# Attention block: max turning and folded bias moved to split fp32r matmuls, with a new score-tile schedule for units 1 to 3

A Trainium2 kernel in raw Bass, reviewed for correctness before it was run.

## The reference

~~~python
import numpy as np
import jax
import jax.numpy as jnp
def _softmax(x, axis=-1):
    return jax.nn.softmax(x, axis=axis)
def _gelu(x):
    return jax.nn.gelu(x, approximate=True)
def _silu(x):
    return jax.nn.silu(x)
def _sigmoid(x):
    return jax.nn.sigmoid(x)
def _layernorm(x, axis=-1, eps=1e-5):
    m = jnp.mean(x, axis=axis, keepdims=True)
    v = jnp.var(x, axis=axis, keepdims=True)
    return (x - m) / jnp.sqrt(v + eps)
def _scatter_add(tgt, idx, src, axis=0):
    return tgt.at[idx].add(src)
def _segment_sum(src, seg, n):
    return jax.ops.segment_sum(src, seg, n)
kernel_name = 'mk_conv_seq_d1_conv_nhwc512_4b5a4b'
def setup_inputs(seed: int = 0):
    np.random.seed(seed)
    _w = jnp.asarray
    def _rec_inputs():
        import jax
        import jax.numpy as jnp
        _gk = jax.random.key(seed)
        x = 7.22e-05 + 1 * jax.random.normal(jax.random.fold_in(_gk, 1), (8, 32, 64, 512), jnp.float32)
        return x
    x = _rec_inputs()
    def _L0_conv_setup():
        import jax, jax.numpy as jnp
        import numpy as np
        IN_DIM = 512
        REDUCED = IN_DIM // 8
        B, C, H, W = (8, 32, 64, IN_DIM)
        key = jax.random.key(seed)
        ks = jax.random.split(key, 9)
        s_in = 1.0 / np.sqrt(IN_DIM)
        inp = {'x': jax.random.normal(ks[0], (B, C, H, W), dtype=jnp.float32), 'wq': jax.random.uniform(ks[1], (IN_DIM, REDUCED), jnp.float32, -s_in, s_in), 'bq': jax.random.uniform(ks[2], (REDUCED,), jnp.float32, -s_in, s_in), 'wk': jax.random.uniform(ks[3], (IN_DIM, REDUCED), jnp.float32, -s_in, s_in), 'bk': jax.random.uniform(ks[4], (REDUCED,), jnp.float32, -s_in, s_in), 'wv': jax.random.uniform(ks[5], (IN_DIM, IN_DIM), jnp.float32, -s_in, s_in), 'bv': jax.random.uniform(ks[6], (IN_DIM,), jnp.float32, -s_in, s_in), 'wo': jax.random.uniform(ks[7], (IN_DIM, IN_DIM), jnp.float32, -s_in, s_in), 'bo': jax.random.uniform(ks[8], (IN_DIM,), jnp.float32, -s_in, s_in)}
        return inp
    _L0_conv_all = _L0_conv_setup()
    _L0_conv_in = {k: v for k, v in _L0_conv_all.items() if k in ('wq', 'bq', 'wk', 'bk', 'wv', 'bv', 'wo', 'bo', )}
    del _L0_conv_all
    return {
        "x": x,
        "L0_conv_wq": _L0_conv_in["wq"],
        "L0_conv_bq": _L0_conv_in["bq"],
        "L0_conv_wk": _L0_conv_in["wk"],
        "L0_conv_bk": _L0_conv_in["bk"],
        "L0_conv_wv": _L0_conv_in["wv"],
        "L0_conv_bv": _L0_conv_in["bv"],
        "L0_conv_wo": _L0_conv_in["wo"],
        "L0_conv_bo": _L0_conv_in["bo"],
    }
def reference(x, L0_conv_wq, L0_conv_bq, L0_conv_wk, L0_conv_bk, L0_conv_wv, L0_conv_bv, L0_conv_wo, L0_conv_bo):
    import jax
    import jax.numpy as jnp
    def _L0_conv_ref(x, wq, bq, wk, bk, wv, bv, wo, bo):
        import jax, jax.numpy as jnp
        import numpy as np
        IN_DIM = 512
        REDUCED = IN_DIM // 8
        B, C, H, W = (8, 32, 64, IN_DIM)
        b, c, h, w = x.shape
        n = c * h
        q = (x @ wq + bq).reshape(b, n, REDUCED)
        k = (x @ wk + bk).reshape(b, n, REDUCED)
        v = (x @ wv + bv).reshape(b, n, w)
        energy = jnp.einsum('bnr,bmr->bnm', q, k)
        attn = jax.nn.softmax(energy, axis=-1)
        out = jnp.einsum('bnm,bmd->bnd', attn, v).reshape(b, c, h, w)
        out = out @ wo + bo
        return out + x
    def _gn(v, G=32, eps=1e-5):
        B_, H_, W_, C_ = v.shape
        g = v.reshape(B_, H_, W_, G, C_ // G)
        m = jnp.mean(g, axis=(1, 2, 4), keepdims=True)
        s = jnp.var(g, axis=(1, 2, 4), keepdims=True)
        return ((g - m) / jnp.sqrt(s + eps)).reshape(v.shape)
    def _ln_c(v, eps=1e-6):
        m = jnp.mean(v, axis=-1, keepdims=True)
        s = jnp.var(v, axis=-1, keepdims=True)
        return (v - m) / jnp.sqrt(s + eps)
    def _ln_t(v, eps=1e-5):
        m = jnp.mean(v, axis=-1, keepdims=True)
        s = jnp.var(v, axis=-1, keepdims=True)
        return (v - m) / jnp.sqrt(s + eps)
    def _to_tokens(v):
        B_, H_, W_, C_ = v.shape
        return v.reshape(B_, H_ * W_, C_)
    def _from_tokens(t, like):
        return t.reshape(like.shape)
    x = _L0_conv_ref(x, L0_conv_wq, L0_conv_bq, L0_conv_wk, L0_conv_bk, L0_conv_wv, L0_conv_bv, L0_conv_wo, L0_conv_bo)
    return x
_drawn_inputs = setup_inputs
def setup_inputs(seed=0):
    import zlib
    import numpy as np
    out = dict(_drawn_inputs(seed))
    spreads = {}
    factors = {'L0_conv_bq': 7.045, 'L0_conv_bk': 8.0, 'L0_conv_bv': 3.793}
    for name, (base, spread) in spreads.items():
        noise = np.random.default_rng([zlib.crc32(name.encode()), seed]).standard_normal(out[name].shape)
        drawn = base * np.exp(spread * noise) if base else spread * noise
        out[name] = jnp.asarray(drawn.astype(out[name].dtype))
    for name, factor in factors.items():
        out[name] = (out[name] * factor).astype(out[name].dtype)
    return out
~~~

## The kernel before

This version passed the check below.

~~~python
import concourse.bass as bass
from concourse import mybir
from contextlib import ExitStack
def attention_block(nc, x, xT, wkq, bkq_dram, wvT, bv, wo, bo, out):
    fp32 = mybir.dt.float32
    fp32r = mybir.dt.float32r
    ALU = mybir.AluOpType
    ACT = mybir.ActivationFunctionType
    AX = mybir.AxisListType
    P = 128
    B, N, D = x.shape
    R = wkq.shape[1] // 2
    KT = D // P
    NT = N // P
    CH = 512
    NU = N // CH
    TPU = CH // P
    LAST = NU - 1
    XC = 256
    NX = N // XC
    TPX = XC // P
    KH = KT // 2
    LATE = NT - TPU
    FREES = TPU + NT
    ACT_KEPT = NT + LAST * LATE
    SUMS = NT - 1
    assert 2 * R == P and NU * CH == N and KT * P == D and D == CH
    x_v = x.rearrange("b (c p t) d -> b c p t d", c=NU, p=P)
    out_v = out.rearrange("b (c p t) d -> (b c) p t d", c=NU, p=P)
    xT_v = xT.rearrange("b c p (k n) -> (b c) p k n", k=KT)
    SCORES_P1 = [(), (), (0,), (1,), (2, 3), (4,), (5, 6), (7,), (8,), (9,), (10,), (11,), (12, 13), (14, 15),
                 (), ()]
    SCORES_P2 = [(0,), (1,), (2, 12), (3,), (4, 13), (5,), (6, 14), (7,), (8, 15), (9,), (10,), (11,),
                 (), (), (), ()]
    ORDER_P2 = [t for tiles in SCORES_P2 for t in tiles]
    TURN_AT = 12
    X_AT = {4: (0, 0), 5: (0, 1), 8: (1, 0), 9: (1, 1)}
    KQ_AT = 10
    with ExitStack() as ctx:
        def sb(name, shape, dt):
            return ctx.enter_context(nc.sbuf_tensor(name, shape, dt))
        def pb(name):
            return ctx.enter_context(nc.psum_tensor(name, [P, 512], fp32))
        def sem(name):
            return ctx.enter_context(nc.semaphore(name))
        xnat = sb("xnat", [P, 2 * TPU, D], fp32)
        xt_in = sb("xt_in", [P, KT, XC], fp32)
        xt_hi = [sb(f"xt_hi{i}", [P, KT, XC], fp32r) for i in range(2)]
        xt_lo = [sb(f"xt_lo{i}", [P, KT, XC], fp32r) for i in range(2)]
        v_hi = sb("v_hi", [P, NT, D], fp32r)
        v_lo = sb("v_lo", [P, NT, D], fp32r)
        k_hl = sb("k_hl", [P, N], fp32r)
        q_hh = sb("q_hh", [P, N], fp32r)
        q_ll = sb("q_ll", [P, N], fp32r)
        w_hi = sb("w_hi", [P, KT, D], fp32r)
        w_lo = sb("w_lo", [P, KT, D], fp32r)
        wkq_hi = sb("wkq_hi", [P, KT, P], fp32r)
        wkq_lo = sb("wkq_lo", [P, KT, P], fp32r)
        ring = sb("ring", [P, NT + TPU, CH], fp32)
        prob = [sb(f"prob{i}", [P, CH], fp32) for i in range(2)]
        prob_hi = [sb(f"prob_hi{i}", [P, CH], fp32r) for i in range(2)]
        prob_lo = [sb(f"prob_lo{i}", [P, CH], fp32r) for i in range(2)]
        key_sum = sb("key_sum", [P, CH], fp32)
        key_max = sb("key_max", [P, CH], fp32)
        neg_row = sb("neg_row", [P, CH], fp32)
        bias_row = sb("bias_row", [P, D], fp32)
        ident = sb("ident", [P, P], fp32)
        ones = sb("ones", [P, P], fp32)
        bkq = sb("bkq", [P, 1], fp32)
        bv_col = sb("bv_col", [P, KT], fp32)
        neg_max = sb("neg_max", [P, TPU], fp32)
        inv_sum = sb("inv_sum", [P, TPU], fp32)
        wkq_in = prob[0][:, :].rearrange("p (t n) -> p t n", t=KT)
        bo_row = key_sum[0:1, :]
        w_in = ring[:, 0:2 * KT, :]
        wvwo_hi = v_hi[:, 0:2 * KT, :]
        wvwo_lo = v_lo[:, 0:2 * KT, :]
        o_ps = [pb(f"o_ps{i}") for i in range(TPU)]
        s_ps = [pb(f"s_ps{i}") for i in range(2)]
        max_ps = pb("max_ps")
        sum_ps = pb("sum_ps")
        kq_ps = [max_ps, sum_ps]
        s_w_in = [sem(f"s_w_in{k}") for k in range(KT)]
        s_b_in = sem("s_b_in")
        s_wkq_in = sem("s_wkq_in")
        s_xt_in = sem("s_xt_in")
        s_x_in = [sem(f"s_x_in{c}") for c in range(NU)]
        s_stored = [sem(f"s_stored{c}") for c in range(NU)]
        s_ident = sem("s_ident")
        s_wvwo_hi = sem("s_wvwo_hi")
        s_wvwo_lo = sem("s_wvwo_lo")
        s_w_ps = sem("s_w_ps")
        s_w_hi = sem("s_w_hi")
        s_wkq_hi = sem("s_wkq_hi")
        s_wkq_lo = sem("s_wkq_lo")
        s_bias_ps = sem("s_bias_ps")
        s_bias = sem("s_bias")
        s_xt_hi = sem("s_xt_hi")
        s_xt_lo = sem("s_xt_lo")
        s_kq_ps = sem("s_kq_ps")
        s_kq_hi = sem("s_kq_hi")
        s_kq_lo = sem("s_kq_lo")
        s_v_ps = sem("s_v_ps")
        s_v_hi = sem("s_v_hi")
        s_v_lo = sem("s_v_lo")
        s_s_ps = sem("s_s_ps")
        s_s_act = sem("s_s_act")
        s_s_dve = sem("s_s_dve")
        s_key_max = sem("s_key_max")
        s_max_ps = sem("s_max_ps")
        s_neg_max = sem("s_neg_max")
        s_row_ps = sem("s_row_ps")
        s_row = sem("s_row")
        s_less = sem("s_less")
        s_prob_hi = sem("s_prob_hi")
        s_prob = sem("s_prob")
        s_prob_lo = sem("s_prob_lo")
        s_key_sum = sem("s_key_sum")
        s_xbias = sem("s_xbias")
        s_weighed = sem("s_weighed")
        s_sum_ps = sem("s_sum_ps")
        s_inv = sem("s_inv")
        s_o_ps = sem("s_o_ps")
        s_o_free = sem("s_o_free")
        block = ctx.enter_context(nc.Block())
        def read(ap):
            return ap.bitcast(fp32)
        def unit_cols(u):
            return bass.ds(u * CH, CH)
        def place(u, t):
            if t < LATE:
                return ring[:, t, :]
            return ring[:, bass.ds(t + (u % 2) * TPU, 1), :].rearrange("p a n -> p (a n)")
        def tiles(b, u):
            return b * (NU * NT) + u * NT
        def sums(b, u):
            return b * (NU * SUMS) + u * SUMS
        def kept(b, u):
            return b * ACT_KEPT + NT + (u - 1) * LATE
        def frees(b, u):
            return TPU + b * FREES + TPU + u * TPU
        @block.sync
        def _(sp):
            def load_xT(b, c):
                n = b * NX + c if isinstance(b, int) else sp.snap(b * NX + c)
                sp.wait_ge(s_xt_lo, b * (2 * NX) + 2 * c)
                sp.dma_start(xt_in[:, :, :], xT_v[n]).then_inc(s_xt_in, 16)
            def xnat_unit(c):
                return xnat[:, c % 2 * TPU:(c % 2 + 1) * TPU, :]
            for k in range(KT):
                for i, w in enumerate((wvT, wo)):
                    sp.dma_start(w_in[:, 2 * k + i, :], w[k * P:(k + 1) * P, :]).then_inc(s_w_in[k], 16)
            sp.dma_start(wkq_in, wkq.rearrange("(t p) r -> p t r", p=P)).then_inc(s_wkq_in, 16)
            sp.dma_start(bkq[:, :], bkq_dram.rearrange("(r a) -> r a", a=1)).then_inc(s_wkq_in, 16)
            sp.dma_start(xt_in[:, :, :], xT_v[0]).then_inc(s_xt_in, 16)
            for t in range(KT):
                sp.dma_start(bv_col[:, t:t + 1],
                             bv[t * P:(t + 1) * P].rearrange("(r a) -> r a", a=1)).then_inc(s_b_in, 16)
            sp.dma_start(bo_row, bo.rearrange("(a n) -> a n", a=1)).then_inc(s_b_in, 16)
            for c in range(1, 3):
                load_xT(0, c)
            for c in range(2):
                sp.dma_start(xnat_unit(c), x_v[0, c]).then_inc(s_x_in[c], 16)
            def store(b, c):
                n = b * NU + c if isinstance(b, int) else sp.snap(b * NU + c)
                sp.wait_ge(s_o_free, frees(b, c + 1))
                sp.dma_start(out_v[n], xnat_unit(c)).then_inc(s_stored[c], 16)
            def load(b, c, after):
                sp.wait_ge(s_stored[(c - 2) % NU], after * 16 + 16)
                sp.dma_start(xnat_unit(c), x_v[b, c]).then_inc(s_x_in[c], 16)
            def batch(b, last_batch):
                for c in range(3, NX):
                    load_xT(b, c)
                if not last_batch:
                    load_xT(b + 1, 0)
                store(b, 0)
                load(b, 2, b)
                store(b, 1)
                load(b, 3, b)
                store(b, 2)
                if last_batch:
                    return
                load(b + 1, 0, b)
                load_xT(b + 1, 1)
                load_xT(b + 1, 2)
                store(b, 3)
                load(b + 1, 1, b)
            with sp.Fori(0, B - 1) as b:
                batch(b, False)
            batch(B - 1, True)
            for j in range(TPU):
                sp.wait_ge(s_o_free, frees(B - 1, LAST) + j + 1)
                sp.dma_start(out_v[B * NU - 1, :, j, :], xnat[:, LAST % 2 * TPU + j, :]).then_inc(s_stored[LAST], 16)
            for c in range(NU):
                sp.wait_ge(s_stored[c], 16 * B if c < LAST else 16 * (B - 1 + TPU))
        @block.gpsimd
        def _(pool):
            nc.gpsimd.memset(ident[:, :], 0.0).then_inc(s_ident, 1)
            nc.gpsimd.memset(ones[:, :], 1.0).then_inc(s_ident, 1)
            pool.wait_ge(s_ident, 2)
            nc.gpsimd.affine_select(out=ident[:, :], in_=ident[:, :], compare_op=ALU.not_equal, fill=1.0,
                                    base=0, pattern=[[-1, P]], channel_multiplier=1).then_inc(s_ident, 1)
            pool.wait_ge(s_bias, 1)
            def add_keys(b, u, m):
                if m > 1:
                    pool.wait_ge(s_key_sum, sums(b, u) + m - 1)
                pool.wait_ge(s_prob, tiles(b, u) + m + 1)
                before = prob[0] if m == 1 else key_sum
                nc.gpsimd.tensor_tensor(key_sum[:, :], before[:, :], prob[m % 2][:, :],
                                        ALU.add).then_inc(s_key_sum, 1)
            def add_bias(b, u, j):
                if j == 0:
                    pool.wait_ge(s_x_in[u], b * 16 + 16)
                tile = xnat[:, u % 2 * TPU + j, :]
                nc.gpsimd.tensor_tensor(tile, tile, bias_row[:, :], ALU.add).then_inc(s_xbias, 1)
            with pool.Fori(0, B) as b:
                for u in range(NU):
                    for m in range(1, NT):
                        add_keys(b, u, m)
                        if m % 3 == 2 and m // 3 < TPU:
                            add_bias(b, u, m // 3)
        @block.scalar
        def _(act):
            for k in range(KT):
                act.wait_ge(s_w_in[k], 32)
                nc.scalar.copy(wvwo_hi[:, 2 * k:2 * k + 2, :], w_in[:, 2 * k:2 * k + 2, :]).then_inc(s_wvwo_hi, 1)
            act.wait_ge(s_wkq_in, 32)
            nc.scalar.copy(wkq_hi[:, :, :], wkq_in).then_inc(s_wkq_hi, 1)
            def x_high(b, c, h):
                if h == 0:
                    act.wait_ge(s_xt_in, b * 16 * NX + 16 * c + 16)
                ks = slice(h * KH, (h + 1) * KH)
                nc.scalar.copy(xt_hi[c % 2][:, ks, :], xt_in[:, ks, :]).then_inc(s_xt_hi, 1)
            def kq_high(b, c):
                s = slice(c * XC, (c + 1) * XC)
                act.wait_ge(s_kq_ps, b * NX + c + 1)
                for dst, src in ((k_hl[0:R, s], 0), (q_hh[R:P, s], R), (q_hh[0:R, s], R)):
                    nc.scalar.activation(dst, kq_ps[c % 2][src:src + R, 0:XC], ACT.Identity,
                                         bias=bkq[src:src + R, :]).then_inc(s_kq_hi, 1)
            def v_high(b, t):
                act.wait_ge(s_v_ps, b * NT + t + 1)
                nc.scalar.copy(v_hi[:, t, :], o_ps[t % TPU][:, :]).then_inc(s_v_hi, 1)
            def keep_scores(b, u, k, t):
                if u is not FIRST:
                    act.wait_ge(s_less, tiles(b, u - 1) + t + 1)
                act.wait_ge(s_s_ps, tiles(b, u) + k + 1)
                nc.scalar.copy(ring[:, t, :], s_ps[k % 2][:, :]).then_inc(s_s_act, 1)
            def exps(b, u, m):
                n = tiles(b, u) + m
                if m >= 2 or (m == 0 and u is not FIRST):
                    act.wait_ge(s_weighed, sums(b, u) + max(m - 1, 0))
                elif m == 1 and u is not FIRST:
                    act.wait_ge(s_o_ps, b * NT + u * TPU)
                act.wait_ge(s_less, n + 1)
                nc.scalar.activation(prob_hi[m % 2][:, :], prob[m % 2][:, :], ACT.Exp).then_inc(s_prob_hi, 1)
                nc.scalar.activation(prob[m % 2][:, :], prob[m % 2][:, :], ACT.Exp).then_inc(s_prob, 1)
            FIRST = 0
            for h in range(2):
                x_high(0, 0, h)
            for t in range(KT):
                act.wait_ge(s_w_ps, t + 1)
                nc.scalar.copy(w_hi[:, t, :], o_ps[t][:, :]).then_inc(s_w_hi, 1)
            for h in range(2):
                x_high(0, 1, h)
            kq_high(0, 0)
            def batch(b, last_batch):
                kq_high(b, 1)
                for t in range(NT):
                    c, i = t // TPX, t % TPX
                    if i == 0 and 0 < c < NX - 1:
                        x_high(b, c + 1, 0)
                        x_high(b, c + 1, 1)
                    if i == 1 and 0 < c < NX - 2:
                        kq_high(b, c + 1)
                    if t == NT - 1:
                        exps(b, FIRST, 0)
                    if t >= LATE:
                        for k in SCORES_P1[t]:
                            keep_scores(b, FIRST, k, k)
                    if t == LATE:
                        kq_high(b, NX - 1)
                    v_high(b, t)
                    if t == NT - 1:
                        exps(b, FIRST, 1)
                    if t < LATE:
                        for k in SCORES_P1[t]:
                            keep_scores(b, FIRST, k, k)
                with act.Fori(0, LAST) as u:
                    for m in range(NT):
                        if 1 <= m < NT - 1:
                            exps(b, u, m + 1)
                        if m == NT - 1:
                            exps(b, u + 1, 0)
                            exps(b, u + 1, 1)
                        for t in SCORES_P2[m]:
                            if t < LATE:
                                keep_scores(b, u + 1, ORDER_P2.index(t), t)
                for m in range(1, NT - 1):
                    exps(b, LAST, m + 1)
                    if not last_batch and m in X_AT:
                        x_high(b + 1, *X_AT[m])
                    if not last_batch and m == KQ_AT:
                        kq_high(b + 1, 0)
            with act.Fori(0, B - 1) as b:
                batch(b, False)
            batch(B - 1, True)
        @block.vector
        def _(dve):
            for k in range(KT):
                dve.wait_ge(s_wvwo_hi, k + 1)
                pair = slice(2 * k, 2 * k + 2)
                nc.vector.tensor_tensor(wvwo_lo[:, pair, :], w_in[:, pair, :], read(wvwo_hi[:, pair, :]),
                                        ALU.subtract).then_inc(s_wvwo_lo, 1)
            dve.wait_ge(s_wkq_hi, 1)
            nc.vector.tensor_tensor(wkq_lo[:, :, :], wkq_in, read(wkq_hi[:, :, :]),
                                    ALU.subtract).then_inc(s_wkq_lo, 1)
            def x_low(b, c, h):
                dve.wait_ge(s_xt_hi, b * (2 * NX) + 2 * c + h + 1)
                ks = slice(h * KH, (h + 1) * KH)
                nc.vector.tensor_tensor(xt_lo[c % 2][:, ks, :], xt_in[:, ks, :], read(xt_hi[c % 2][:, ks, :]),
                                        ALU.subtract).then_inc(s_xt_lo, 1)
            def kq_low(b, c):
                s = slice(c * XC, (c + 1) * XC)
                for dst, hi, r, n in ((k_hl[R:P, s], k_hl[0:R, s], 0, 1), (q_ll[R:P, s], q_hh[R:P, s], R, 3),
                                      (q_ll[0:R, s], q_hh[R:P, s], R, 3)):
                    dve.wait_ge(s_kq_hi, b * 3 * NX + 3 * c + n)
                    nc.vector.scalar_tensor_tensor(out=dst, in0=kq_ps[c % 2][r:r + R, 0:XC], scalar=bkq[r:r + R, :],
                                                   in1=read(hi), op0=ALU.add,
                                                   op1=ALU.subtract).then_inc(s_kq_lo, 1)
            def v_low(b, t):
                dve.wait_ge(s_v_hi, b * NT + t + 1)
                ins = nc.vector.tensor_tensor(v_lo[:, t, :], o_ps[t % TPU][:, :], read(v_hi[:, t, :]), ALU.subtract)
                if t < NT - TPU:
                    ins.then_inc(s_v_lo, 1)
                else:
                    ins.then_inc(s_o_free, 1)
            def take_scores(b, u, k, t):
                order = list(range(NT)) if u is FIRST else ORDER_P2
                def in_ring(kk):
                    if u is FIRST:
                        dve.wait_ge(s_s_act, b * ACT_KEPT + kk + 1)
                    elif order[kk] < LATE:
                        dve.wait_ge(s_s_act, kept(b, u) + order[kk] + 1)
                    else:
                        dve.wait_ge(s_s_dve, b * (LAST * TPU) + (u - 1) * TPU + order[kk] - LATE + 1)
                if t >= LATE and u is not FIRST:
                    dve.wait_ge(s_s_ps, tiles(b, u) + k + 1)
                    nc.vector.tensor_scalar(place(u, t), s_ps[k % 2][:, :], 1.0, None, ALU.mult).then_inc(s_s_dve, 1)
                if k == 0:
                    return
                if k == 1:
                    in_ring(0)
                else:
                    dve.wait_ge(s_key_max, sums(b, u) + k - 1)
                in_ring(k)
                before = place(u, order[0]) if k == 1 else key_max[:, :]
                nc.vector.tensor_tensor(key_max[:, :], place(u, t), before, ALU.max).then_inc(s_key_max, 1)
            def query_max(b, u):
                dve.wait_ge(s_max_ps, b * NU + u + 1)
                nc.vector.tensor_reduce(neg_max[:, :], max_ps[:, :].rearrange("p (j m) -> p j m", j=TPU), AX.X,
                                        ALU.max, negate=True).then_inc(s_neg_max, 1)
            def keep_row(b, u):
                if u is not FIRST:
                    dve.wait_ge(s_less, tiles(b, u))
                dve.wait_ge(s_row_ps, b * NU + u + 1)
                nc.vector.tensor_copy(neg_row[:, :], max_ps[:, :]).then_inc(s_row, 1)
            def less_max(b, u, m):
                if m >= 2 or u is not FIRST:
                    dve.wait_ge(s_prob_lo, tiles(b, u) + m - 1)
                if m >= 2:
                    dve.wait_ge(s_key_sum, sums(b, u) + max(m - 2, 1))
                elif u is not FIRST:
                    dve.wait_ge(s_key_sum, sums(b, u) - 1 + m)
                dve.wait_ge(s_row, b * NU + u + 1)
                nc.vector.tensor_tensor(prob[m % 2][:, :], place(u, m), neg_row[:, :], ALU.add).then_inc(s_less, 1)
            def prob_low(b, u, m):
                dve.wait_ge(s_prob, tiles(b, u) + m + 1)
                nc.vector.tensor_tensor(prob_lo[m % 2][:, :], prob[m % 2][:, :], read(prob_hi[m % 2][:, :]),
                                        ALU.subtract).then_inc(s_prob_lo, 1)
            def finish(b, u, j):
                dve.wait_ge(s_o_ps, b * NT + u * TPU + j + 1)
                tile = xnat[:, bass.ds((u % 2) * TPU + j, 1), :].rearrange("p a n -> p (a n)")
                nc.vector.scalar_tensor_tensor(out=tile, in0=o_ps[j][:, :], scalar=inv_sum[:, j:j + 1], in1=tile,
                                               op0=ALU.mult, op1=ALU.add).then_inc(s_o_free, 1)
            FIRST = 0
            def unit(b, u, last, last_batch=False):
                for m in range(NT - 1):
                    if m < NT - 2:
                        less_max(b, u, m + 2)
                    elif not last:
                        less_max(b, u + 1, 0)
                    prob_low(b, u, m + 1)
                    if last:
                        if not last_batch and m in X_AT:
                            x_low(b + 1, *X_AT[m])
                        if not last_batch and m == KQ_AT:
                            kq_low(b + 1, 0)
                        continue
                    for t in SCORES_P2[m]:
                        take_scores(b, u + 1, ORDER_P2.index(t), t)
                    if m == TURN_AT:
                        query_max(b, u + 1)
                    if m == TURN_AT + 1:
                        keep_row(b, u + 1)
                if not last:
                    less_max(b, u + 1, 1)
                dve.wait_ge(s_sum_ps, b * NU + u + 1)
                dve.wait_ge(s_xbias, b * NT + u * TPU + TPU)
                dve.wait_ge(s_o_free, frees(b, u))
                nc.vector.reciprocal(inv_sum[:, :], sum_ps[:, 0:TPU]).then_inc(s_inv, 1)
                dve.wait_ge(s_inv, b * NU + u + 1)
                for j in range(TPU):
                    finish(b, u, j)
                if not last:
                    prob_low(b, u + 1, 0)
            for h in range(2):
                x_low(0, 0, h)
            for t in range(KT):
                dve.wait_ge(s_w_hi, t + 1)
                nc.vector.tensor_tensor(w_lo[:, t, :], o_ps[t][:, :], read(w_hi[:, t, :]),
                                        ALU.subtract).then_inc(s_o_free, 1)
            dve.wait_ge(s_bias_ps, 1)
            nc.vector.tensor_copy(bias_row[:, :], s_ps[0][:, :]).then_inc(s_bias, 1)
            for h in range(2):
                x_low(0, 1, h)
            kq_low(0, 0)
            def batch(b, last_batch):
                kq_low(b, 1)
                for t in range(NT):
                    c, i = t // TPX, t % TPX
                    if i == 0 and 0 < c < NX - 1:
                        x_low(b, c + 1, 0)
                        x_low(b, c + 1, 1)
                    if i == 1 and 0 < c < NX - 2:
                        kq_low(b, c + 1)
                    if t == LATE:
                        kq_low(b, NX - 1)
                    if t >= LATE:
                        for k in SCORES_P1[t]:
                            take_scores(b, FIRST, k, k)
                    if t == NT - 2:
                        query_max(b, FIRST)
                    if t == NT - 1:
                        keep_row(b, FIRST)
                        less_max(b, FIRST, 0)
                        less_max(b, FIRST, 1)
                    v_low(b, t)
                    if t == NT - 1:
                        prob_low(b, FIRST, 0)
                    if t < LATE:
                        for k in SCORES_P1[t]:
                            take_scores(b, FIRST, k, k)
                with dve.Fori(0, LAST) as u:
                    unit(b, u, False)
                unit(b, LAST, True, last_batch)
            with dve.Fori(0, B - 1) as b:
                batch(b, False)
            batch(B - 1, True)
        @block.tensor
        def _(pe):
            def product3(ps, stat_hi, stat_lo, mov_hi, mov_lo, first, last):
                nc.tensor.matmul(ps, stat_hi, mov_hi, start=first, stop=False)
                nc.tensor.matmul(ps, stat_hi, mov_lo, start=False, stop=False)
                return nc.tensor.matmul(ps, stat_lo, mov_hi, start=False, stop=last)
            def project_kq(b, c):
                pe.wait_ge(s_xt_lo, b * (2 * NX) + 2 * c + 2)
                if c >= 2:
                    pe.wait_ge(s_kq_hi, b * 3 * NX + 3 * (c - 1))
                    pe.wait_ge(s_kq_lo, b * 3 * NX + 3 * (c - 1))
                for k in range(KT):
                    mm = product3(kq_ps[c % 2][:, 0:XC], wkq_hi[:, k, :], wkq_lo[:, k, :], xt_hi[c % 2][:, k, :],
                                  xt_lo[c % 2][:, k, :], k == 0, k == KT - 1)
                mm.then_inc(s_kq_ps, 1)
            def kq_ready(b, c):
                pe.wait_ge(s_kq_hi, b * 3 * NX + 3 * (c + 1))
                pe.wait_ge(s_kq_lo, b * 3 * NX + 3 * (c + 1))
            def k_ready(b, t):
                pe.wait_ge(s_kq_hi, b * 3 * NX + 3 * (t // TPX) + 1)
                pe.wait_ge(s_kq_lo, b * 3 * NX + 3 * (t // TPX) + 1)
            def make_v(b, t, between=()):
                if t >= TPU:
                    pe.wait_ge(s_v_lo, b * (NT - TPU) + t - TPU + 1)
                else:
                    pe.wait_ge(s_o_free, b * FREES + t + 1)
                c, s = t // TPX, slice(t % TPX * P, (t % TPX + 1) * P)
                for k in range(KT):
                    mm = product3(o_ps[t % TPU][:, :], xt_hi[c % 2][:, k, s], xt_lo[c % 2][:, k, s],
                                  w_hi[:, k, :], w_lo[:, k, :], k == 0, k == KT - 1)
                    if k == KT - 1:
                        mm.then_inc(s_v_ps, 1)
                    for step in between[k:k + 1]:
                        step()
            def scores(b, u, k, t):
                if k >= 2:
                    before = k - 2 if u is FIRST else ORDER_P2[k - 2]
                    if u is FIRST:
                        pe.wait_ge(s_s_act, b * ACT_KEPT + before + 1)
                    elif before < LATE:
                        pe.wait_ge(s_s_act, kept(b, u) + before + 1)
                    else:
                        pe.wait_ge(s_s_dve, b * (LAST * TPU) + (u - 1) * TPU + before - LATE + 1)
                s = slice(t * P, (t + 1) * P)
                nc.tensor.matmul(s_ps[k % 2][:, :], k_hl[:, s], q_hh[:, unit_cols(u)], start=True, stop=False)
                nc.tensor.matmul(s_ps[k % 2][:, :], k_hl[:, s], q_ll[:, unit_cols(u)], start=False,
                                 stop=True).then_inc(s_s_ps, 1)
            def transpose_max(b, u):
                pe.wait_ge(s_key_max, sums(b, u) + SUMS)
                for j in range(TPU):
                    js = slice(j * P, (j + 1) * P)
                    mm = nc.tensor.transpose(max_ps[:, js], key_max[:, js], ident[:, :])
                mm.then_inc(s_max_ps, 1)
            def turn_max(b, u):
                pe.wait_ge(s_neg_max, b * NU + u + 1)
                for j in range(TPU):
                    mm = nc.tensor.matmul(max_ps[:, j * P:(j + 1) * P],
                                          neg_max[:, j:j + 1].to_broadcast([P, P]), ident[:, :],
                                          start=True, stop=True)
                mm.then_inc(s_row_ps, 1)
            def sum_rows(b, u):
                pe.wait_ge(s_key_sum, sums(b, u) + SUMS)
                for j in range(TPU):
                    mm = nc.tensor.matmul(sum_ps[:, j:j + 1], key_sum[:, j * P:(j + 1) * P], ones[:, 0:1],
                                          start=True, stop=True)
                mm.then_inc(s_sum_ps, 1)
            def weigh_v(b, u, m, between=None):
                n = tiles(b, u) + m
                first, last = m == 0, m == NT - 1
                hi, lo = prob_hi[m % 2], prob_lo[m % 2]
                pe.wait_ge(s_prob_hi, n + 1)
                if last:
                    pe.wait_ge(s_prob_lo, n + 1)
                    for j in range(TPU):
                        js = slice(j * P, (j + 1) * P)
                        product3(o_ps[j][:, :], hi[:, js], lo[:, js], v_hi[:, m, :], v_lo[:, m, :],
                                 False, True).then_inc(s_o_ps, 1)
                        if j == 0:
                            sum_rows(b, u)
                    return
                for j in range(TPU):
                    js = slice(j * P, (j + 1) * P)
                    if first:
                        pe.wait_ge(s_o_free, frees(b, u) - TPU + j + 1)
                    nc.tensor.matmul(o_ps[j][:, :], hi[:, js], v_hi[:, m, :], start=first, stop=False)
                    nc.tensor.matmul(o_ps[j][:, :], hi[:, js], v_lo[:, m, :], start=False, stop=False)
                    if between and j == 0:
                        between()
                pe.wait_ge(s_prob_lo, n + 1)
                for j in range(TPU):
                    mm = nc.tensor.matmul(o_ps[j][:, :], lo[:, j * P:(j + 1) * P], v_hi[:, m, :],
                                          start=False, stop=False)
                mm.then_inc(s_weighed, 1)
            FIRST = 0
            def unit(b, u, last, last_batch=False):
                for m in range(NT):
                    if last:
                        if not last_batch and m == KQ_AT:
                            project_kq(b + 1, 0)
                        weigh_v(b, u, m)
                    elif m == 0:
                        weigh_v(b, u, m, lambda: scores(b, u + 1, 0, ORDER_P2[0]))
                    else:
                        for t in SCORES_P2[m]:
                            scores(b, u + 1, ORDER_P2.index(t), t)
                        if m == TURN_AT:
                            transpose_max(b, u + 1)
                        if m == TURN_AT + 1:
                            turn_max(b, u + 1)
                        weigh_v(b, u, m)
            for k in range(KT):
                pe.wait_ge(s_wvwo_lo, k + 1)
                for t in range(KT):
                    ts = slice(t * P, (t + 1) * P)
                    mm = product3(o_ps[t][:, :], wvwo_hi[:, 2 * k, ts], wvwo_lo[:, 2 * k, ts],
                                  wvwo_hi[:, 2 * k + 1, :], wvwo_lo[:, 2 * k + 1, :], k == 0, k == KT - 1)
                    if k == KT - 1:
                        mm.then_inc(s_w_ps, 1)
            pe.wait_ge(s_b_in, 16 * (KT + 1))
            pe.wait_ge(s_ident, 3)
            for k in range(KT):
                nc.tensor.matmul(s_ps[0][:, :], bv_col[:, k:k + 1].to_broadcast([P, P]), w_in[:, 2 * k + 1, :],
                                 start=(k == 0), stop=False)
            nc.tensor.matmul(s_ps[0][:, :], ones[0:1, :], bo_row, start=False, stop=True).then_inc(s_bias_ps, 1)
            pe.wait_ge(s_wkq_lo, 1)
            project_kq(0, 0)
            project_kq(0, 1)
            pe.wait_ge(s_o_free, KT)
            pe.wait_ge(s_bias, 1)
            def batch(b, last_batch):
                for t in range(NT):
                    c, i = t // TPX, t % TPX
                    if i == 1 and 0 < c < NX - 2:
                        project_kq(b, c + 1)
                    if t == 2:
                        kq_ready(b, 1)
                    steps = [lambda k=k: scores(b, FIRST, k, k) for k in SCORES_P1[t]]
                    if t == NT - 4:
                        k_ready(b, SCORES_P1[t][-1])
                        make_v(b, t, [*steps, lambda: project_kq(b, NX - 1)])
                    elif t == NT - 3:
                        make_v(b, t, [lambda: k_ready(b, NT - 1), *steps])
                        kq_ready(b, NX - 1)
                    elif t == NT - 2:
                        make_v(b, t, [lambda: None, lambda: transpose_max(b, FIRST), lambda: None,
                                      lambda: turn_max(b, FIRST)])
                    else:
                        make_v(b, t)
                        if steps:
                            k_ready(b, SCORES_P1[t][-1])
                        for step in steps:
                            step()
                with pe.Fori(0, LAST) as u:
                    unit(b, u, False)
                unit(b, LAST, True, last_batch)
                if not last_batch:
                    pe.wait_ge(s_inv, b * NU + NU)
                    project_kq(b + 1, 1)
            with pe.Fori(0, B - 1) as b:
                batch(b, False)
            batch(B - 1, True)
def _laid_out(i, np):
    x = np.ascontiguousarray(i["x"])
    b, h, w, d = x.shape
    p, n, k = 128, h * w, d // 128
    units, tiles = n // 512, 4
    xT = x.reshape(b, units, p, tiles, k, p).transpose(0, 1, 3, 5, 4, 2)
    xT = xT.reshape(b, units, 2, 2, p, k, p).transpose(0, 1, 2, 4, 5, 3, 6)
    return {
        "x": x.reshape(b, n, d),
        "xT": xT.reshape(b, 2 * units, p, k * 2 * p),
        "wkq": np.concatenate([i["L0_conv_wk"], i["L0_conv_wq"]], axis=1),
        "bkq": np.concatenate([i["L0_conv_bk"], i["L0_conv_bq"]]),
        "wvT": i["L0_conv_wv"].T,
        "bv": i["L0_conv_bv"],
        "wo": i["L0_conv_wo"],
        "bo": i["L0_conv_bo"],
    }
def kernel(**inputs):
    import numpy as _np
    import concourse.bacc as _bacc
    from concourse import mybir as _mybir
    from concourse.bass_utils import run_bass_kernel_spmd as _run
    nc = _bacc.Bacc("TRN2", target_bir_lowering=False, num_devices=1)
    arrays, args = {}, []
    for name, a in _laid_out(inputs, _np).items():
        a = _np.ascontiguousarray(a)
        arrays[f"in_{name}_dram"] = a
        args.append(nc.dram_tensor(f"in_{name}_dram", a.shape, _mybir.dt.from_np(a.dtype), kind="ExternalInput").ap())
    n_out = arrays["in_x_dram"].shape
    args.append(nc.dram_tensor("out_0_dram", n_out, _mybir.dt.float32, kind="ExternalOutput").ap())
    attention_block(nc, *args)
    r = _run(nc, [arrays], core_ids=[0])
    return r.results[0]["out_0_dram"].reshape(inputs["x"].shape)
~~~

## The change

The plain fp32 matmuls that turn the column maxima and fold the value bias through `wo` become fp32r matmuls on high and low parts, accumulated in PSUM. For units 1 to 3, ACT and DVE split `key_max` into `max_hi` and `max_lo`, held in the halves of `xt_hi[1]` and `xt_lo[1]` that are idle then. `SCORES_P2` is packed to finish one step earlier, which leaves step `PARTS_AT` for the split before the turn at `TURN_AT`. The output bias `bo` is broadcast by DMA and added on DVE instead of through a ones-row matmul.

~~~diff
--- before.py
+++ after.py
@@ -29,11 +29,12 @@
     out_v = out.rearrange("b (c p t) d -> (b c) p t d", c=NU, p=P)
     xT_v = xT.rearrange("b c p (k n) -> (b c) p k n", k=KT)
     SCORES_P1 = [(), (), (0,), (1,), (2, 3), (4,), (5, 6), (7,), (8,), (9,), (10,), (11,), (12, 13), (14, 15),
                  (), ()]
-    SCORES_P2 = [(0,), (1,), (2, 12), (3,), (4, 13), (5,), (6, 14), (7,), (8, 15), (9,), (10,), (11,),
-                 (), (), (), ()]
+    SCORES_P2 = [(0,), (1, 2), (3,), (12, 4), (5,), (13, 6), (7,), (14, 8), (9,), (15, 10), (11,),
+                 (), (), (), (), ()]
     ORDER_P2 = [t for tiles in SCORES_P2 for t in tiles]
+    PARTS_AT = 11
     TURN_AT = 12
     X_AT = {4: (0, 0), 5: (0, 1), 8: (1, 0), 9: (1, 1)}
     KQ_AT = 10
     with ExitStack() as ctx:
@@ -64,15 +65,22 @@
         key_max = sb("key_max", [P, CH], fp32)
         neg_row = sb("neg_row", [P, CH], fp32)
         bias_row = sb("bias_row", [P, D], fp32)
         ident = sb("ident", [P, P], fp32)
-        ones = sb("ones", [P, P], fp32)
+        ident_r = sb("ident_r", [P, P], fp32r)
+        ones = sb("ones", [P, 1], fp32)
         bkq = sb("bkq", [P, 1], fp32)
         bv_col = sb("bv_col", [P, KT], fp32)
+        bv_hi = sb("bv_hi", [P, KT], fp32r)
+        bv_lo = sb("bv_lo", [P, KT], fp32r)
         neg_max = sb("neg_max", [P, TPU], fp32)
+        neg_hi = sb("neg_hi", [P, TPU], fp32r)
+        neg_lo = sb("neg_lo", [P, TPU], fp32r)
         inv_sum = sb("inv_sum", [P, TPU], fp32)
+        max_hi = xt_hi[1][:, 0:KH, :].rearrange("p k n -> p (k n)")
+        max_lo = xt_lo[1][:, 0:KH, :].rearrange("p k n -> p (k n)")
         wkq_in = prob[0][:, :].rearrange("p (t n) -> p t n", t=KT)
-        bo_row = key_sum[0:1, :]
+        bo_row = key_sum
         w_in = ring[:, 0:2 * KT, :]
         wvwo_hi = v_hi[:, 0:2 * KT, :]
         wvwo_lo = v_lo[:, 0:2 * KT, :]
         o_ps = [pb(f"o_ps{i}") for i in range(TPU)]
@@ -92,8 +100,11 @@
         s_w_ps = sem("s_w_ps")
         s_w_hi = sem("s_w_hi")
         s_wkq_hi = sem("s_wkq_hi")
         s_wkq_lo = sem("s_wkq_lo")
+        s_bv_hi = sem("s_bv_hi")
+        s_bv_lo = sem("s_bv_lo")
+        s_ident_r = sem("s_ident_r")
         s_bias_ps = sem("s_bias_ps")
         s_bias = sem("s_bias")
         s_xt_hi = sem("s_xt_hi")
         s_xt_lo = sem("s_xt_lo")
@@ -106,10 +117,14 @@
         s_s_ps = sem("s_s_ps")
         s_s_act = sem("s_s_act")
         s_s_dve = sem("s_s_dve")
         s_key_max = sem("s_key_max")
+        s_max_hi = sem("s_max_hi")
+        s_max_lo = sem("s_max_lo")
         s_max_ps = sem("s_max_ps")
         s_neg_max = sem("s_neg_max")
+        s_neg_hi = sem("s_neg_hi")
+        s_neg_lo = sem("s_neg_lo")
         s_row_ps = sem("s_row_ps")
         s_row = sem("s_row")
         s_less = sem("s_less")
         s_prob_hi = sem("s_prob_hi")
@@ -155,9 +170,9 @@
             sp.dma_start(xt_in[:, :, :], xT_v[0]).then_inc(s_xt_in, 16)
             for t in range(KT):
                 sp.dma_start(bv_col[:, t:t + 1],
                              bv[t * P:(t + 1) * P].rearrange("(r a) -> r a", a=1)).then_inc(s_b_in, 16)
-            sp.dma_start(bo_row, bo.rearrange("(a n) -> a n", a=1)).then_inc(s_b_in, 16)
+            sp.dma_start(bo_row[:, :], bo.rearrange("(a n) -> a n", a=1).to_broadcast([P, D])).then_inc(s_b_in, 16)
             for c in range(1, 3):
                 load_xT(0, c)
             for c in range(2):
                 sp.dma_start(xnat_unit(c), x_v[0, c]).then_inc(s_x_in[c], 16)
@@ -256,8 +271,12 @@
                 nc.scalar.activation(prob[m % 2][:, :], prob[m % 2][:, :], ACT.Exp).then_inc(s_prob, 1)
             FIRST = 0
             for h in range(2):
                 x_high(0, 0, h)
+            act.wait_ge(s_b_in, 16 * (KT + 1))
+            nc.scalar.copy(bv_hi[:, :], bv_col[:, :]).then_inc(s_bv_hi, 1)
+            act.wait_ge(s_ident, 3)
+            nc.scalar.copy(ident_r[:, :], ident[:, :]).then_inc(s_ident_r, 1)
             for t in range(KT):
                 act.wait_ge(s_w_ps, t + 1)
                 nc.scalar.copy(w_hi[:, t, :], o_ps[t][:, :]).then_inc(s_w_hi, 1)
             for h in range(2):
@@ -288,8 +307,11 @@
                 with act.Fori(0, LAST) as u:
                     for m in range(NT):
                         if 1 <= m < NT - 1:
                             exps(b, u, m + 1)
+                        if m == PARTS_AT:
+                            act.wait_ge(s_key_max, sums(b, u + 1) + SUMS)
+                            nc.scalar.copy(max_hi, key_max[:, :]).then_inc(s_max_hi, 1)
                         if m == NT - 1:
                             exps(b, u + 1, 0)
                             exps(b, u + 1, 1)
                         for t in SCORES_P2[m]:
@@ -358,8 +380,16 @@
             def query_max(b, u):
                 dve.wait_ge(s_max_ps, b * NU + u + 1)
                 nc.vector.tensor_reduce(neg_max[:, :], max_ps[:, :].rearrange("p (j m) -> p j m", j=TPU), AX.X,
                                         ALU.max, negate=True).then_inc(s_neg_max, 1)
+                dve.wait_ge(s_neg_max, b * NU + u + 1)
+                nc.vector.tensor_scalar(neg_hi[:, :], neg_max[:, :], 1.0, None, ALU.mult).then_inc(s_neg_hi, 1)
+                dve.wait_ge(s_neg_hi, b * NU + u + 1)
+                nc.vector.tensor_tensor(neg_lo[:, :], neg_max[:, :], read(neg_hi[:, :]),
+                                        ALU.subtract).then_inc(s_neg_lo, 1)
+            def key_max_low(b, u):
+                dve.wait_ge(s_max_hi, b * LAST + u)
+                nc.vector.tensor_tensor(max_lo, key_max[:, :], read(max_hi), ALU.subtract).then_inc(s_max_lo, 1)
             def keep_row(b, u):
                 if u is not FIRST:
                     dve.wait_ge(s_less, tiles(b, u))
                 dve.wait_ge(s_row_ps, b * NU + u + 1)
@@ -397,8 +427,10 @@
                             kq_low(b + 1, 0)
                         continue
                     for t in SCORES_P2[m]:
                         take_scores(b, u + 1, ORDER_P2.index(t), t)
+                    if m == PARTS_AT:
+                        key_max_low(b, u + 1)
                     if m == TURN_AT:
                         query_max(b, u + 1)
                     if m == TURN_AT + 1:
                         keep_row(b, u + 1)
@@ -414,14 +446,16 @@
                 if not last:
                     prob_low(b, u + 1, 0)
             for h in range(2):
                 x_low(0, 0, h)
+            dve.wait_ge(s_bv_hi, 1)
+            nc.vector.tensor_tensor(bv_lo[:, :], bv_col[:, :], read(bv_hi[:, :]), ALU.subtract).then_inc(s_bv_lo, 1)
             for t in range(KT):
                 dve.wait_ge(s_w_hi, t + 1)
                 nc.vector.tensor_tensor(w_lo[:, t, :], o_ps[t][:, :], read(w_hi[:, t, :]),
                                         ALU.subtract).then_inc(s_o_free, 1)
             dve.wait_ge(s_bias_ps, 1)
-            nc.vector.tensor_copy(bias_row[:, :], s_ps[0][:, :]).then_inc(s_bias, 1)
+            nc.vector.tensor_tensor(bias_row[:, :], s_ps[0][:, :], bo_row[:, :], ALU.add).then_inc(s_bias, 1)
             for h in range(2):
                 x_low(0, 1, h)
             kq_low(0, 0)
             def batch(b, last_batch):
@@ -503,19 +537,28 @@
                 nc.tensor.matmul(s_ps[k % 2][:, :], k_hl[:, s], q_hh[:, unit_cols(u)], start=True, stop=False)
                 nc.tensor.matmul(s_ps[k % 2][:, :], k_hl[:, s], q_ll[:, unit_cols(u)], start=False,
                                  stop=True).then_inc(s_s_ps, 1)
             def transpose_max(b, u):
-                pe.wait_ge(s_key_max, sums(b, u) + SUMS)
+                if u is FIRST:
+                    pe.wait_ge(s_key_max, sums(b, u) + SUMS)
+                else:
+                    pe.wait_ge(s_max_lo, b * LAST + u)
                 for j in range(TPU):
                     js = slice(j * P, (j + 1) * P)
-                    mm = nc.tensor.transpose(max_ps[:, js], key_max[:, js], ident[:, :])
+                    if u is FIRST:
+                        mm = nc.tensor.transpose(max_ps[:, js], key_max[:, js], ident[:, :])
+                    else:
+                        nc.tensor.matmul(max_ps[:, js], max_hi[:, js], ident_r[:, :], start=True, stop=False)
+                        mm = nc.tensor.matmul(max_ps[:, js], max_lo[:, js], ident_r[:, :], start=False, stop=True)
                 mm.then_inc(s_max_ps, 1)
             def turn_max(b, u):
-                pe.wait_ge(s_neg_max, b * NU + u + 1)
+                pe.wait_ge(s_neg_lo, b * NU + u + 1)
                 for j in range(TPU):
-                    mm = nc.tensor.matmul(max_ps[:, j * P:(j + 1) * P],
-                                          neg_max[:, j:j + 1].to_broadcast([P, P]), ident[:, :],
-                                          start=True, stop=True)
+                    js = slice(j * P, (j + 1) * P)
+                    nc.tensor.matmul(max_ps[:, js], neg_hi[:, j:j + 1].to_broadcast([P, P]), ident_r[:, :],
+                                     start=True, stop=False)
+                    mm = nc.tensor.matmul(max_ps[:, js], neg_lo[:, j:j + 1].to_broadcast([P, P]), ident_r[:, :],
+                                          start=False, stop=True)
                 mm.then_inc(s_row_ps, 1)
             def sum_rows(b, u):
                 pe.wait_ge(s_key_sum, sums(b, u) + SUMS)
                 for j in range(TPU):
@@ -573,14 +616,15 @@
                     mm = product3(o_ps[t][:, :], wvwo_hi[:, 2 * k, ts], wvwo_lo[:, 2 * k, ts],
                                   wvwo_hi[:, 2 * k + 1, :], wvwo_lo[:, 2 * k + 1, :], k == 0, k == KT - 1)
                     if k == KT - 1:
                         mm.then_inc(s_w_ps, 1)
-            pe.wait_ge(s_b_in, 16 * (KT + 1))
-            pe.wait_ge(s_ident, 3)
+            pe.wait_ge(s_bv_lo, 1)
+            pe.wait_ge(s_ident_r, 1)
             for k in range(KT):
-                nc.tensor.matmul(s_ps[0][:, :], bv_col[:, k:k + 1].to_broadcast([P, P]), w_in[:, 2 * k + 1, :],
-                                 start=(k == 0), stop=False)
-            nc.tensor.matmul(s_ps[0][:, :], ones[0:1, :], bo_row, start=False, stop=True).then_inc(s_bias_ps, 1)
+                mm = product3(s_ps[0][:, :], bv_hi[:, k:k + 1].to_broadcast([P, P]),
+                              bv_lo[:, k:k + 1].to_broadcast([P, P]), wvwo_hi[:, 2 * k + 1, :],
+                              wvwo_lo[:, 2 * k + 1, :], k == 0, k == KT - 1)
+            mm.then_inc(s_bias_ps, 1)
             pe.wait_ge(s_wkq_lo, 1)
             project_kq(0, 0)
             project_kq(0, 1)
             pe.wait_ge(s_o_free, KT)
~~~

## The check

The check is the build for the chip, then a run in the instruction-level simulator with its race detector on. The run must end, and the outputs must be finite and agree with the reference within bounds. The ways it can end:

A. it passes
B. a data race: two accesses to the same memory (SBUF, PSUM or DRAM) that nothing orders, a PSUM bank conflict among them
C. a semaphore race: a wait that different increments can meet, or an increment or clear that is not ordered with a wait and can change what the wait sees
D. deadlock or hang: instructions wait on each other for ever, whether the build finds the cycle, the simulator stops, or the run times out
E. NaN or inf turns up in an output or on the way
F. wrong values: finite, but they differ from the reference by more than the check allows
G. a read of memory that was never written or still holds another tile's data, or an access out of bounds
H. the build refuses the kernel: no space, an operand or instruction that the hardware rules do not allow, or a check of the builder such as low-precision accumulation
I. the chip stops the program with an error

## The review, before the run

**Borrowed buffers, the riskiest part.** `max_hi` and `max_lo` alias `xt_hi[1]` and `xt_lo[1]`.
- The last chunk there is c = 7, last read by `make_v(b, 15)`. ACT's `v_high(b, 15)` waits for `s_v_ps`, and DVE's `v_low(b, 15)` follows `s_v_hi`. Both precede the unit loop.
- The next tenant is chunk 1 of batch b+1, written at `X_AT` steps 8 and 9 of the LAST unit.
- The final PE read of the maxima is at step 12 of u = 2. ACT's later `exps` wait on `s_weighed`, and DVE has passed `s_max_ps` in `query_max`.
- Between units the same two chains protect the rewrite. DVE's read of `max_hi` is covered by ACT's later `s_less` waits.
- Unit FIRST still needs the x buffers. It keeps `nc.tensor.transpose` on `key_max`, waiting directly on `s_key_max`.

**`key_max`.** ACT copies it after `s_key_max >= sums(b, u + 1) + SUMS`. DVE subtracts after `s_max_hi`, so the next unit's DVE write follows ACT's read; it follows DVE's own read through `s_max_lo`, PE and the `s_max_ps` wait in `query_max`.

**Counts.** `s_max_hi` and `s_max_lo` rise three times a batch. The wait `b * LAST + u`, called with u+1, asks for 3b+1 to 3b+3. `s_neg_hi` and `s_neg_lo` rise four times a batch against `b * NU + u + 1`.

**Schedule.** `SCORES_P2` has 16 entries and 16 tiles. `ORDER_P2` is 0,1,2,3,12,4,5,13,6,7,14,8,9,15,10,11.
- Early tiles stay ascending for `s_s_act`, and late tiles stay ascending for `s_s_dve`.
- ACT overwrites ring tile t at step m with t ≤ m+1. `less_max(u, m+1)` was issued at DVE step m−1, so this cannot stall.
- The s_ps handoff is k−2. At step 1, k=2 needs tile 0, kept at ACT step 0. At step 3, k=5 needs tile 3, kept at step 2. At step 4, k=6 needs tile 12, taken by DVE at step 3.
- At step 10, k=15 needs tile 15, taken at DVE step 9. That needs `exps(10)`, hence `weigh_v(8)`, which PE has already issued.
- DVE finishes `key_max` at step 10. ACT splits it at step 11 after `exps(12)`. DVE subtracts after `prob_low(12)`, and PE turns at step 12. No cycle.
- `s_ps[0]` and `s_ps[1]` at k < 2 have no wait. The wait in the preceding unit's `transpose_max`, on `s_key_max` for unit FIRST and on `s_max_lo` for the others, still implies that every score was taken.

**PSUM.** Each 128-column slice runs start then stop before the next slice's start clears the bank's written bits. The Trainium skill's PSUM page says bits are cleared but data stays, so closed slices survive. `turn_max` overwrites `max_ps` only after `s_neg_lo`, which follows the reduce.

**Preamble.**
- ACT waits for all five DMAs (`16 * (KT + 1)`) before `bv_hi`. DVE then makes `bv_lo`, PE waits on it, and DVE waits on `s_bias_ps`. The DVE read of `bo_row` is therefore ordered after its DMA.
- Pool first writes `key_sum` after `s_bias`, which that same read increments.
- `s_ident_r` carries the ordering of `ident` and `ones` to PE.
- SP issues the bias loads before any wait, and Pool raises `s_ident` before its wait on `s_bias`, so ACT's new waits cannot close a loop.
- `wvwo_hi` and `wvwo_lo` are overwritten only by the later V tiles.

**Same-engine reads.** `neg_max` to `neg_hi` to `neg_lo` are each separated by a semaphore wait.

**Space.** Declared SBUF is about 210,040 bytes per partition, against about 212,800 usable. Shrinking `ones` pays for `ident_r`. The only remaining use is `ones[:, 0:1]`.

**Numerics.** The bias keeps three of the four partial products and adds `bo` in fp32. An error in the maximum is the same for all keys of a query, so it cancels in softmax.

**Least trusted.** The fp32r stationary operand with a zero step, `neg_hi[:, j:j + 1].to_broadcast([P, P])`, and the DRAM `to_broadcast` are new forms. The first existed with fp32 operands. The second is a legal repeating source under the skill's DMA page. Moving widths of 128 and 512 respect the bank limit.

Chances: A 86, B 4, C 1, D 2, E 1, F 2, G 1, H 3, I 0.

Forecast: A

## The result

The version passed the check.

## Why

**Score order against the split.** On ACT the block at `PARTS_AT` stands before the step's `keep_scores` loop. It waits on `act.wait_ge(s_key_max, sums(b, u + 1) + SUMS)`, which needs all 15 max operations. The new `SCORES_P2` places its last tile, 11, at step 10, so ACT keeps it before reaching that wait at step 11.

The old table placed tile 11 at step 11. With it, ACT would have waited for a max that DVE could not form, because `take_scores` for tile 11 waits on `s_s_act`, and that increment comes later in ACT's order. That variant was not run.

**Split against the turn.** At step 11 ACT runs `exps(12)`, which needs `weigh_v(10)`, and then the split. PE waits for `s_max_lo` at step 12, ahead of `weigh_v(12)`. A split at step 13 would sit behind `exps(14)`, which needs `weigh_v(12)`, and would hang. That too was not run.

**Score banks.** From place 2 on, a PE score of units 1 to 3 waits for the tile two places earlier in `ORDER_P2`.
- Late tiles hold places 4, 7, 10 and 13. Their successors at 6, 9, 12 and 15 come one step after DVE takes them.
- The other predecessors are kept by ACT at an earlier step.
- ACT's ring rewrite needs tile t ≤ m+1 to be consumed, which `exps(m+1)` in the same step (at step 0, an `exps` issued before the unit's steps) has already waited for.

**Borrowed x halves.** `max_hi` and `max_lo` lie in the second x buffer, idle after the last `make_v`.
- The DVE subtract raises `s_max_lo`, PE turns the maxima, and a later `weigh_v` raises `s_weighed`. ACT's `exps` waits on that before rewriting `max_hi` or loading chunk 1 of the next batch.
- DVE rewrites `max_lo` only after `dve.wait_ge(s_max_ps, b * NU + u + 1)` in `query_max`.
- Unit 0 keeps the direct fp32 transpose. Its maxima are finished during the V phase, when this buffer still holds x.

**Counts.** The split runs three times a batch, and `b * LAST + u` receives u = 1, 2, 3. The negated-max split runs four times, matching `b * NU + u + 1`.

**PSUM.** In `max_ps` each 128-column group is closed before the next `start=True`. The skill's PSUM page says such a start clears written bits over the bank but leaves the data. Issuing all four high products first and then the low ones would have let later starts clear earlier bits, so low parts would overwrite high parts in the first three groups.

**Bias.** ACT waits for `16 * (KT + 1)` before `bv_hi`. DVE then waits on `s_bv_hi`, so its `bo_row` read follows the DMA. Pool's first write to that memory waits on `s_bias`, raised by that read. PE's reads of `wvwo_hi` precede `make_v` in PE order, and `s_v_ps` holds back the overwrite.

**Numbers.** Each maximum is the same for all keys of a query, so a small error cancels in softmax. The folded bias keeps three partial products.

**Unsettled.** Only the pass is shown. No error size, timing or run with a part removed is given.

## On a chip

The simulator's pass does not settle the accuracy of the split fp32r products on silicon, nor whether the new schedule is faster; nothing shown measures either. For PSUM written bits, the skill's PSUM page reports trn2 measurements that fit the order used here, in which each column group closes before the next starts.

## The review in hindsight

The forecast was right. The deciding step was the schedule walk: "DVE finishes `key_max` at step 10. ACT splits it at step 11 after `exps(12)`", together with its sample of which step frees a score bank.

It did not point out that ACT's split precedes `keep_scores` within the step. That makes finishing at step 10 a requirement rather than a convenience.

Two remarks could be sharper. Covering DVE's read of `max_hi` by "later `s_less` waits" is right, but it does not name the increments meant: those of the `less_max` calls that DVE issues after the subtract, from step 12 of the same unit on. "Shrinking `ones` pays for `ident_r`" is not needed by the review's own figures, which leave about 2,800 bytes spare.

## What to carry to other kernels

When a new whole-result step is put into a software pipeline, list each engine's order inside that step. A wait for the full result must stand after that engine's own last contribution to it. When an idle buffer is borrowed, name the last reader of the old contents and a semaphore chain from the last borrowed read to the next owner's write. For split products sharing a PSUM bank, finish each column group before the next start.
